# A change to a kernel

A Trainium2 kernel in raw Bass. Each change is traced through the code before it is run; then its result is given, and at the end why.

## The inputs

From the reference program:

~~~python
kernel_name = 'mk_seq_postln_d2_jaxref_r4_2f2ebc'
~~~

The reference program's inputs, by name, type and shape:

~~~text
L0_attn_x: float32 [8, 512, 256]
L0_attn_past_kv: float32 [16, 16, 16]
L0_attn_W_qkv: float32 [256, 768]
L0_attn_gn_weight: float32 [16]
L0_attn_gn_bias: float32 [16]
L0_ffn_W_fc: float32 [1024, 256]
L0_ffn_ln_w: float32 [1024]
L0_ffn_ln_b: float32 [1024]
L0_ffn_W_proj: float32 [256, 1024]
L1_attn_Wq: float32 [256, 256]
L1_attn_Wk: float32 [256, 256]
L1_attn_Wv: float32 [256, 256]
L1_attn_lambda_params: float32 [4]
L1_attn_g1: float32 [256]
L1_attn_g2: float32 [16]
L1_attn_g3: float32 [256]
L1_attn_W1: float32 [256, 256]
L1_attn_W2: float32 [256, 256]
L1_ffn_w_router: float32 [256, 8]
L1_ffn_wi: float32 [8, 256, 1024]
L1_ffn_wo: float32 [8, 1024, 256]
~~~

## The kernel

This version passes the check below. Parts that the changes do not touch are left out, as marked.

~~~python
from contextlib import ExitStack
import numpy as np
import concourse.bass as bass
from concourse import mybir
F32 = mybir.dt.float32
F32R = mybir.dt.float32r
BF16 = mybir.dt.bfloat16
I32 = mybir.dt.int32
U32 = mybir.dt.uint32
ALU = mybir.AluOpType
ACT = mybir.ActivationFunctionType
AX = mybir.AxisListType
P = 128
BATCH, SEQ, DIM = 8, 512, 256
TOKENS = BATCH * SEQ
TILES = TOKENS // P
TPB = SEQ // P
KD = DIM // P
HEADS, HD = 16, 16
HPK = P // HD
HID = 1024
NH = HID // P
LN_EPS = 1e-5
# ... lines 24 to 29 left out
GROUPS = UNIT // P
HALF = 64
RING = 3
RUN = 4
ROWS4 = DIM // RUN
EXPERTS, CAP, TOPK, MGROUPS = 8, 160, 2, 2
TPG = TILES // MGROUPS
# ... lines 37 to 43 stand in the diff
    gamma = 1.0 - 2.0 ** (-5.0 - np.arange(HEADS, dtype=np.float64))
    p = np.arange(P)
    parts = {}
# ... lines 47 to 61 left out
    parts["first"] = np.tile(EXPERTS - np.arange(EXPERTS), (P, 1))
    parts["firsthalf"] = (p % HD < HD // 2).astype(np.float64)[:, None]
    parts["sums"] = np.stack([(p // 32 % 2 == k) / (32.0 * HID) for k in range(2)], 1)
    parts["rmseps"] = np.full((P, 1), RMS_EPS)
# ... lines 66 to 72 stand in the diff
    at, where = 0, {}
    for name, a in parts.items():
        where[name] = (at, a.shape[1])
        at += a.shape[1]
    return np.concatenate([a for a in parts.values()], 1).astype(np.float32), where
LAYER0_CONSTS = ("block", "decay", "qdecay", "kdecay", "tiledecay", "even", "odd")
# ... lines 79 to 81 left out
class Signal:
    def __init__(self, net, ctx, name, head=0):
        self.sem = ctx.enter_context(net.nc.semaphore(name))
        self.head = head
        net.signals.append(self.sem)
        if head:
            net.nc.sync.sem_inc(self.sem, head)
    def after(self, count):
        return count + self.head
class Steps:
    def __init__(self, sem):
        self.sem, self.base, self.k = sem, 0, 0
    def done(self, more=0):
        self.k += more
        return self.base + self.k
    def enter(self, i, per):
        self.entry, self.per = self.base + self.k, per
        self.base, self.k = self.entry + i * per, 0
    def leave(self, times):
        assert self.k == self.per, (self.k, self.per)
        self.base, self.k = self.entry + times * self.per, 0
class Net:
    def __init__(self, nc, ctx, args):
        self.nc, self.args, self.ctx = nc, args, ctx
        self.sb = lambda name, shape, dt=F32: ctx.enter_context(nc.sbuf_tensor(name, shape, dt))
        self.passed = ctx.enter_context(nc.semaphore("passed"))
        self.passed_act = ctx.enter_context(nc.semaphore("passed_act"))
        self.passed_pool = ctx.enter_context(nc.semaphore("passed_pool"))
        self.x_res = self.sb("x_res", [P, TILES, DIM])
        self.w1T = self.sb("w1T", [P, KD, DIM])
        self.w2T = self.sb("w2T", [P, KD, DIM])
# ... lines 113 to 122 stand in the diff
        for name, (at, n) in WHERE.items():
# ... lines 124 to 140 left out
        self.signals = []
        self.par_in, self.g_in, self.wr_in = (Signal(self, ctx, n) for n in ("par_in", "g_in", "wr_in"))
        self.signals = []
# ... lines 144 to 146 left out
def retention(net, ctx):
    nc, a = net.nc, net.args
    def sb(name, shape, dt=F32):
        return ctx.enter_context(nc.sbuf_tensor("r_" + name, shape, dt))
# ... lines 151 to 157 stand in the diff
    rT, yT, square = sb("rT", [P, KD, SEQ]), sb("yT", [P, KD, SEQ]), sb("square", [P, P])
    xin = [sb(f"xin{i}", [P, DIM]) for i in range(4)]
    two = range(2)
# ... lines 161 to 191 left out
    xT_ready = sig("xT_ready")
# ... lines 193 to 217 left out
    rstd_ready = sig("rstd_ready")
# ... lines 219 to 225 stand in the diff
        with sp.Fori(0, BATCH) as b:
            for t in range(TPB):
                sp.wait_ge(x_turned.sem, x_turned.after(b * TPB + (t + 1 - 4)))
                sp.wait_ge(x_kept.sem, x_kept.after(b * TPB + (t + 1 - 4)))
                sp.dma_start(xin[t][:, :], x_rows[bass.ds(b * TPB + t, 1), :, :].rearrange("a p d -> (a p) d"))\
                    .then_inc(x_in[t].sem, 16)
    @block.gpsimd
    def _(pool):
# ... lines 234 to 250 left out
        steps = Steps(pool_step.sem)
# ... lines 252 to 469 left out
        steps = Steps(dve_step.sem)
# ... lines 471 to 516 left out
        scale, shift, tmp = (gaff[:, j, :] for j in range(3))
# ... lines 518 to 539 left out
        def add_rows(b, t):
            i = b * TPB + t
            dve.wait_ge(back_made.sem, back_made.after(i + 1))
            dve.wait_ge(x_kept.sem, x_kept.after(i + 1))
            dve.tensor_tensor(y1[t][:, :], pB[t % 2], flat(i), ALU.add).then_inc(back_taken.sem, 1)
            dve.wait_ge(back_taken.sem, back_taken.after(i + 1))
            dve.bn_stats(bst[:, t, :], y1[t][:, :]).then_inc(steps.sem, 1)
            dve.wait_ge(steps.sem, steps.done(1))
            dve.sem_inc(net.passed, 1)
            dve.bn_aggr(mv[:, t, :], bst[:, t, :]).then_inc(mv_ready.sem, 1)
        def norm_rows(b, t):
            i = b * TPB + t
            dve.wait_ge(rstd_ready.sem, rstd_ready.after(i + 1))
            dve.tensor_scalar(flat(i), y1[t][:, :], mv[:, t, 0:1], rstd[:, t:t + 1], ALU.subtract, ALU.mult)
# ... lines 554 to 585 left out
def rstd_of(pool, steps, out, var, eps, net, scale=1.0):
    pool.sem_inc(net.passed_pool, 1)
    pool.tensor_scalar(out, var, scale, eps, ALU.mult, ALU.add).then_inc(steps.sem, 1)
    pool.wait_ge(steps.sem, steps.done(1))
    return pool.tensor_tensor(out, out, net.table["minushalf"][:, 0:out.shape[1]], ALU.pow)
def batches(eng, body, steps=None, per=0):
# ... lines 592 to 602 left out
class Phase:
    def __init__(self, net, ctx, prefix):
        self.net, self.ctx, self.prefix = net, ctx, prefix
    def sb(self, name, shape, dt=F32):
        return self.ctx.enter_context(self.net.nc.sbuf_tensor(f"{self.prefix}_{name}", shape, dt))
# ... lines 608 to 614 stand in the diff
    raw_fc = ph.sb("raw_fc", [P, NH, DIM])
    raw_pj = ph.sb("raw_pj", [P, KD, HID])
# ... lines 617 to 628 left out
    sums, total, quant, turned, taken, step = (ph.sig(n) for n in ("sums", "total", "quant", "turned", "taken", "step"))
# ... lines 630 to 632 left out
        banks.append(([(sq[n], m, k) for k in range(KD) for m in range(KD)], dst))
# ... lines 634 to 647 left out
    block = ctx.enter_context(nc.Block())
# ... lines 649 to 666 left out
        for dst, src in ((net.gnw, "L0_attn_gn_weight"), (net.gnb, "L0_attn_gn_bias")):
# ... lines 668 to 679 left out
    def _(act):
        for n in range(SQUARES):
            dst = banks[n][1]
            act.wait_ge(turned.sem, turned.after(n + 1))
            nc.scalar.activation(dst, shaped(bank_of(n), dst), ACT.Copy).then_inc(taken_act.sem, 1)
    @block.vector
    def _(dve):
        steps = Steps(step.sem)
# ... lines 688 to 701 left out
        for j, raw in enumerate((raw_fc, raw_pj)):
# ... lines 703 to 727 left out
        for n, (blocks, _) in enumerate(banks):
# ... lines 729 to 746 left out
def ternary_ffn(net, ctx):
    nc = net.nc
    ph = Phase(net, ctx, "f")
    two, four = range(2), range(4)
# ... lines 751 to 754 left out
# ... lines 755 to 761 stand in the diff
    pS = ph.ps("pS", [P, SEQ])
    pB = pS[:, 0:TPB * 2].rearrange("p (t s) -> p t s", s=2)
    turned, xh_ready, xl_ready = (ph.sig(n) for n in ("turned", "xh_ready", "xl_ready"))
    up_made, gelued, high, split, squared = ph.sig("up_made"), ph.sig("gelued", 2), ph.sig("high"), ph.sig("split", NH), ph.sig("squared")
    down_made, y_taken = ph.sig("down_made", 4), ph.sig("y_taken", 2 * TPB)
    summed, sums_kept, sums_made, sums_taken = ph.sig("summed", 2), ph.sig("sums_kept"), ph.sig("sums_made"), ph.sig("sums_taken")
# ... lines 768 to 783 stand in the diff
# ... lines 784 to 786 left out
            mm.then_inc(turned.sem, 1)
# ... lines 788 to 876 left out
    def _(pool):
        steps = Steps(pool_step.sem)
        def inner(b):
            pool.wait_ge(var_ready.sem, var_ready.after(b + 1))
            rstd_of(pool, steps, rs[:, :], var[:, :], LN_EPS, net).then_inc(rs_ready.sem, 1)
        def outer(b):
            pool.wait_ge(rows_ready.sem, rows_ready.after(b + 1))
            rstd_of(pool, steps, yrs[:, :], ymv[:, :, 1], LN_EPS, net).then_inc(yrs_ready.sem, 1)
            pool.wait_ge(yrs_ready.sem, yrs_ready.after(b + 1))
            mean_square = net.q_rs[:, b * TPB:(b + 1) * TPB]
            pool.tensor_tensor(mean_square, yrs[:, :], yrs[:, :], ALU.mult).then_inc(steps.sem, 1)
            pool.wait_ge(steps.sem, steps.done(1))
            pool.tensor_tensor(mean_square, mean_square, ymv[:, :, 1], ALU.mult).then_inc(steps.sem, 1)
            pool.wait_ge(steps.sem, steps.done(1))
            rstd_of(pool, steps, mean_square, mean_square, RMS_EPS, net).then_inc(q_rs_ready.sem, 1)
        for b in range(BATCH):
            inner(b)
            outer(b)
# ... lines 895 to 901 stand in the diff
        def low_part(b, c):
            n = NH * b + c
            dve.wait_ge(high.sem, high.after(n + 1))
# ... lines 905 to 941 left out
        def norm(b):
            dve.wait_ge(yrs_ready.sem, yrs_ready.after(b + 1))
            for t in range(TPB):
                ins = dve.tensor_scalar(net.x_res[:, b * TPB + t, :], y[:, t, :], ymv[:, t, 0:1], yrs[:, t:t + 1], ALU.subtract, ALU.mult)
            ins.then_inc(steps.sem, 1)
            dve.wait_ge(steps.sem, steps.done(1))
# ... lines 948 to 968 left out
def attention_inputs(net, ctx):
    nc, a = net.nc, net.args
    ph = Phase(net, ctx, "q")
    two = range(2)
    held = lambda name, shape, dt=F32: net.projections.enter_context(nc.sbuf_tensor(name, shape, dt))
    net.ring = [held(f"t_ring{i}", [P, GROUPS * HEADS // RUN, HALF * RUN]) for i in range(RING)]
    net.q = [held(f"t_q{i}", [P, HEADS, HALF]) for i in two]
    own, net.signals = net.signals, []
    net.ring_zeroed = Signal(net, net.projections, "ring_zeroed")
    net.ring_in = [Signal(net, net.projections, f"ring_in{i}") for i in range(RING)]
    net.q_in = [Signal(net, net.projections, f"q_in{i}") for i in two]
    net.signals = own
# ... lines 981 to 992 left out
# ... lines 993 to 1006 stand in the diff
        for b in range(BATCH):
            for n in range(3):
                sp.wait_ge(item_ready.sem, item_ready.after(ITEMS * b + KD * (n + 1)))
                if n == 0:
                    sp.dma_start(net.q_dram[:, b * SEQ:(b + 1) * SEQ].rearrange("(k p) t -> p k t", p=P), res_q).then_inc(stored[n].sem, 16)
# ... lines 1012 to 1087 left out
        steps = Steps(step.sem)
# ... lines 1089 to 1091 left out
        def norm(b, p):
            if not isinstance(b, int) or b >= 2:
                dve.wait_ge(turned.sem, turned.after(b - 1))
                dve.sem_inc(net.passed, 1)
            for t in range(TPB):
                ins = dve.tensor_scalar(xn[p][:, t, :], tile_of(net, b * TPB + t), net.q_rs[:, bass.ds(b * TPB + t, 1)], None, ALU.mult)
            ins.then_inc(xn_ready.sem, 1)
# ... lines 1099 to 1137 left out
        first = (m // 2 * GROUPS + j) * P + m % 2 * HALF
        src = net.q_dram.rearrange("(h e) t -> e h t", e=HD)[:, :, first:first + HALF]
        sp.dma_start(net.q[m % 2][j * HD:(j + 1) * HD, :, :], src).then_inc(net.q_in[m % 2].sem, 16)
def load_diagonal(net, sp, part, m, i):
    runs = HEADS // RUN
    for j in range(GROUPS):
        first = ((m // 2 * GROUPS + j) * P + m % 2 * HALF) * RUN
        src = net.kv_dram[part].rearrange("(a p) t -> p a t", p=HD)[:, :, first:first + HALF * RUN]
# ... lines 1146 to 1150 left out
def per_token_attention(net, ctx):
    nc, a = net.nc, net.args
    ph = Phase(net, ctx, "t")
    two = range(2)
# ... lines 1155 to 1171 left out
        ph.sig(n, 4) for n in ("a_made", "a_taken", "t_made", "t_taken", "o_made", "o_taken", "u_made", "u_taken"))
    w_made, w_squared, w_scaled, summed = (ph.sig(n, 2) for n in ("w_made", "w_squared", "w_scaled", "summed"))
# ... lines 1174 to 1180 stand in the diff
        for m in range(1, CHUNKS):
            if m >= 2:
                sp.wait_ge(a_made.sem, a_made.after(SETS * (m - 1)))
                load_queries(net, sp, m)
                sp.wait_ge(o_made.sem, o_made.after(SETS * (m - 1)))
                load_keys(net, sp, m)
            sp.wait_ge(a_made.sem, a_made.after(SETS * m))
            load_values(net, sp, m)
    @block.tensor
    def _(pe):
# ... lines 1191 to 1295 left out
        steps = Steps(step.sem)
# ... lines 1297 to 1372 left out
def attention_mlp_and_route(net, ctx):
    nc, a = net.nc, net.args
    ph = Phase(net, ctx, "m")
    net.wi = [net.sb(f"wi{i}", [P, KD, HID]) for i in range(2)]
    net.wo = [net.sb(f"wo{i}", [P, NH, DIM]) for i in range(2)]
    own, net.signals = net.signals, []
# ... lines 1379 to 1384 stand in the diff
    ac = ph.sb("ac", [P, TPB, DIM])
# ... lines 1386 to 1390 left out
    yst, ymv, yrs = ph.sb("yst", [P, TPB, 6]), ph.sb("ymv", [P, TPB, 2]), ph.sb("yrs", [P, TPB])
# ... lines 1392 to 1397 left out
    copied, turned, aT_ready = (ph.sig(n) for n in ("copied", "turned", "aT_ready"))
    h_made, gelued, y_made, y_taken = ph.sig("h_made"), ph.sig("gelued"), ph.sig("y_made", 2), ph.sig("y_taken", 2)
    s_ready, mv_ready, yrs_ready, xn_ready = (ph.sig(n) for n in ("s_ready", "mv_ready", "yrs_ready", "xn_ready"))
    z_turned, xT_ready, l_made, l_taken = ph.sig("z_turned", 2), ph.sig("xT_ready", 1), ph.sig("l_made", 1), ph.sig("l_taken", 1)
    step, pool_step = ph.sig("step"), ph.sig("pool_step")
    lg = net.lg
    pr, s8, tmp = ph.sb("pr", [P, TILES, EXPERTS]), ph.sb("s8", [P, TILES, EXPERTS]), ph.sb("tmp", [P, TILES, EXPERTS])
    m1 = ph.sb("m1", [P, TILES])
# ... lines 1406 to 1413 stand in the diff
    slots, sources = (route[:, at - KEPT:at - KEPT + n] for at, n in (WHERE["slots"], WHERE["sources"]))
# ... lines 1415 to 1420 stand in the diff
        body(0, False, True)
        with eng.Fori(1, GB) as b:
# ... lines 1423 to 1425 left out
            if steps:
# ... lines 1427 to 1444 stand in the diff
        def base(b):
            pool.wait_ge(y_taken.sem, y_taken.after(2 * b))
            pool.sem_inc(net.passed_pool, 1)
# ... lines 1448 to 1465 left out
    def _(pe):
# ... lines 1467 to 1509 left out
        def count(g, kept):
            pe.wait_ge(mask_ready.sem, mask_ready.after(g + 1))
            pe.wait_ge(l_taken.sem, l_taken.after(kept))
            chosen = mask[:, g, :, :, :].rearrange("p k t e -> p (k t) e")
            pe.matmul(pC, tri[:, :], chosen.rearrange("p n e -> p (n e)"), start=True, stop=False, skip_group_check=True)
            for n in range(PAIRS - 1):
                behind = PAIRS - 1 - n
# ... lines 1517 to 1519 left out
        def ids(g):
            if g == 0:
                pe.wait_ge(xT_ready.sem, xT_ready.after(2 * BATCH))
            pe.wait_ge(given_ready.sem, given_ready.after(g + 1))
            for n in range(PAIRS):
# ... lines 1525 to 1532 stand in the diff
                turn_x(b - 1, 0)
            if behind:
# ... lines 1535 to 1554 left out
    def _(act):
# ... lines 1556 to 1594 left out
        all_batches(act, body)
# ... lines 1596 to 1601 stand in the diff
        def rows(b):
# ... lines 1603 to 1616 left out
        def norm(b):
            dve.wait_ge(yrs_ready.sem, yrs_ready.after(b + 1))
            dve.wait_ge(z_turned.sem, z_turned.after(2 * b))
            for t in range(TPB):
                ins = dve.tensor_scalar(xn[:, t, :], y[:, t, :], ymv[:, t, 0:1], yrs[:, t:t + 1], ALU.subtract, ALU.mult)
            ins.then_inc(xn_ready.sem, 1)
            for t in range(TPB):
                ins = dve.tensor_scalar(tile_of(net, b * TPB + t), y[:, t, :], ymv[:, t, 0:1], yrs[:, t:t + 1], ALU.subtract, ALU.mult)
            ins.then_inc(x_kept.sem, 1)
            dve.wait_ge(x_kept.sem, x_kept.after(b + 1))
# ... lines 1627 to 1629 left out
        def choose(g):
# ... lines 1631 to 1646 left out
            for k in range(TOPK):
# ... lines 1648 to 1658 left out
                if k < TOPK - 1:
                    dve.scalar_tensor_tensor(out=prg, in0=chosen, scalar=-2.0, in1=prg, op0=ALU.mult, op1=ALU.add).then_inc(steps.sem, 1)
                    dve.wait_ge(steps.sem, steps.done(1))
            dve.sem_inc(mask_ready.sem, 1)
        def give(g):
# ... lines 1664 to 1670 stand in the diff
                .then_inc(p_taken.sem, 1)
            dve.wait_ge(p_taken.sem, p_taken.after(g + 1))
# ... lines 1673 to 1694 stand in the diff
            dve.wait_ge(steps.sem, steps.done(1))
            dve.tensor_copy(net.y_id[:, g, :], idf[:, 1, 0, :])
            dve.tensor_copy(net.y_id[mine, 2, :], idf[mine, 1, 1, :]).then_inc(steps.sem, 1)
# ... lines 1698 to 1707 left out
        for src, dst in ((net.table["tri"], tri), (net.table["ones"], ones)):
# ... lines 1709 to 1717 left out
# ... lines 1718 to 1723 stand in the diff
    sp.dma_start(net.wo[p][:, :, :], a["L1_ffn_wo"][bass.ds(e, 1), :, :].rearrange("a (k p) n -> p (a k) n", p=P)).then_inc(net.w_in[p].sem, 16)
def fetch_rows(net, pool, e, r):
    n = RTILES[r][1]
# ... lines 1727 to 1739 stand in the diff
    yo = [ph.sb(f"yo{i}", [P, 3, DIM]) for i in two]
# ... lines 1741 to 1750 stand in the diff
    def in_pairs(eng, body, steps=None, per=0):
        with eng.Fori(0, EXPERTS // 2 - 1) as i:
# ... lines 1753 to 1756 left out
            if steps:
# ... lines 1758 to 1770 stand in the diff
            if r == 1:
                pool.wait_ge(d_dve.sem, d_dve.after(e + 1))
# ... lines 1773 to 1793 stand in the diff
# ... lines 1794 to 1796 left out
            for k in range(KD):
                for r, (r0, n) in enumerate(RTILES):
# ... lines 1799 to 1805 stand in the diff
                    pe.wait_ge(h_split.sem, h_split.after(NH * e + c - 3))
                terms = [(w, x, k) for w, x in ((wih, xh), (wih, xl), (wil, xh)) for k in range(KD)]
                for j, (w, x, k) in enumerate(terms):
                    mm = pe.matmul(pH[c % 4][:, :], w[:, k, c * P:(c + 1) * P], x[p][:, k, :], start=(j == 0), stop=(j == len(terms) - 1))
# ... lines 1810 to 1816 stand in the diff
                    pe.wait_ge(d_act.sem, d_act.after(2 * e + 1))
                elif later(e, 1):
                    if r == 0:
                        pe.wait_ge(d_act.sem, d_act.after(2 * e))
                    else:
                        pe.wait_ge(d_dve.sem, d_dve.after(e))
                terms = [(h, w, c) for h, w in ((hh, woh), (hh, wol), (hl, woh)) for c in range(NH)]
                for j, (h, w, c) in enumerate(terms):
# ... lines 1825 to 1830 stand in the diff
        def wi_part(e, p):
            act.wait_ge(w_in[p].sem, w_in[p].after(16 * (e - p) + 32))
            if later(e, 1):
                act.wait_ge(h_made.sem, h_made.after(NH * e))
            nc.scalar.activation(wih[:, :, :], wi[p][:, :, :], ACT.Copy).then_inc(wi_high.sem, 1)
        def wo_part(e, p):
            if later(e, 1):
                act.wait_ge(d_made.sem, d_made.after(3 * e))
            nc.scalar.activation(woh[:, :, :], wo[p][:, :, :], ACT.Copy).then_inc(wo_high.sem, 1)
        def body(e, p, behind):
            if later(e, 1):
                act.wait_ge(d_made.sem, d_made.after(3 * e))
            for c in range(NH):
                act.wait_ge(h_made.sem, h_made.after(NH * e + c + 1))
# ... lines 1845 to 1867 stand in the diff
            for k in range(KD):
                ins = dve.tensor_copy(xh[p][:, k, :], pX[k][:, :])
            ins.then_inc(step.sem, 1)
            dve.wait_ge(step.sem, step.after(e + 1))
# ... lines 1872 to 1874 left out
        def body(e, p, behind):
            for c in range(NH):
                dve.wait_ge(h_high.sem, h_high.after(NH * e + c + 1))
                dve.scalar_tensor_tensor(out=hl[:, c, :], in0=pH[c % 4][:, :], scalar=0.0, in1=hh[:, c, :],
                                         op0=ALU.max, op1=ALU.subtract).then_inc(h_split.sem, 1)
                if c == 3 and later(e, 1):
                    wo_part(e, p)
# ... lines 1882 to 1981 stand in the diff
            with ExitStack() as ctx:
                done = ctx.enter_context(nc.semaphore("shown"))
                block = ctx.enter_context(nc.Block())
                src = net.att_res if shown == "att" else net.x_res
                @block.sync
                def _(sp):
                    sp.dma_start(out.rearrange("b (t p) d -> p (b t) d", p=P), src[:, :, :]).then_inc(done, 16)
                    sp.wait_ge(done, 16)
# ... lines 1990 to 2003 left out
~~~

## The check

Each version is built for the chip and then run in the instruction-level simulator with its race detector on. The run must end, and the outputs must be finite and agree with the reference within bounds. A version can fail by a data race, a semaphore race, a deadlock, NaN or inf, wrong values, a read of memory that it has not written, or a refusal by the build. The simulator fills memory that was never written with NaN and refuses most reads of bytes that still belong to an earlier tile. The race detector takes semaphore waits and drains, with what follows from them, as order. Queue order serves between TensorE's matmuls and transposes, except in the row-tile case below; on another engine it does not order a compute instruction's write after an earlier compute instruction's read, whatever the distance. It also counts as data races, when nothing orders them, two engines on one PSUM bank and 32-partition quadrant, reads included; two matmuls from different row tiles of one tiling mode into one bank and quadrant; and two Pool instructions in which different Q7 cores both read or both write the same 16 partitions, the cores being counted from each operand's start partition. A wait on an engine's compute instruction covers its earlier compute instructions. Most reads of SBUF or PSUM bytes last written under another tensor's name are refused, padding included.

## Change 1, to the kernel above

~~~diff
--- before.py
+++ after.py
@@ -37,7 +37,8 @@
 ROWS = MGROUPS * CAP
 SLOTS = EXPERTS * ROWS
 RTILES = [(0, 128), (128, 128), (256, 64)]
-NOWHERE = TOPK * TOKENS
+NOWHERE = TOKENS
+WORDS = 6
 SPARE = CAP - P
 PAIRS = TOPK * TPG
 def constant_table(names, of_them):
@@ -66,7 +67,7 @@
     parts["minushalf"] = np.full((P, HEADS), -0.5)
     parts["slots"] = np.tile(np.arange(CAP) + 1, (P, 1))
     group, k, t = np.meshgrid(np.arange(MGROUPS), np.arange(TOPK), np.arange(TPG), indexing="ij")
-    of_tile = np.stack([0 * t, (group * TPG + t) * P, k * TOKENS - NOWHERE], -1)
+    of_tile = np.stack([0 * t, (group * TPG + t) * P, 0 * t - NOWHERE], -1)
     of_row = np.array([1, 0, 0])
     parts["sources"] = of_tile.reshape(1, -1) + p[:, None] * np.tile(of_row, TOPK * MGROUPS * TPG)[None, :]
     parts = {name: a for name, a in parts.items() if (name in names) == of_them}
@@ -113,10 +114,11 @@
         self.q_dram = nc.dram_tensor("q_dram", [DIM, TOKENS], F32).ap()
         self.kv_dram = nc.dram_tensor("kv_dram", [2, ROWS4, TOKENS * RUN], F32).ap()
         self.x_dram = nc.dram_tensor("x_dram", [TOKENS, DIM], F32).ap()
-        self.y_dram = nc.dram_tensor("y_dram", [TOPK * TOKENS, DIM], F32).ap()
+        self.sum_dram = nc.dram_tensor("sum_dram", [TOKENS, DIM], F32).ap()
         self.att_res = self.sb("att_res", [P, TILES, DIM])
         self.lg = self.sb("lg", [P, TILES, EXPERTS])
         self.gates = self.sb("gates", [P, TOPK, TILES])
+        self.slot_gate = self.sb("slot_gate", [P, 3, EXPERTS])
         self.x_id, self.y_id = self.sb("x_id", [P, 3, EXPERTS], U32), self.sb("y_id", [P, 3, EXPERTS], U32)
         self.const = self.sb("const", [P, KEPT])
         self.table = {}
@@ -151,7 +153,7 @@
     def ps(name, shape):
         return ctx.enter_context(nc.psum_tensor("r_" + name, shape, F32))
     def sig(name, head=0):
-        return Signal(net, ctx, "r_" + name, head)
+        return Signal(net, net.short, "r_" + name, head)
     w, pkv_raw, w_in = net.w, net.pkv_raw, net.w0_in
     pkv = sb("pkv", [P, KD, P])
     gnw, gnb, gn_in = net.gnw, net.gnb, net.gn_in
@@ -219,7 +221,6 @@
     pool_step = sig("pool_step")
     dve_step = sig("dve_step")
     x_rows = a["L0_attn_x"].rearrange("b (t p) d -> (b t) p d", p=P)
-    nc.all_engine_barrier()
     block = ctx.enter_context(nc.Block())
     @block.sync
     def _(sp):
@@ -608,7 +609,7 @@
     def ps(self, name, shape):
         return self.ctx.enter_context(self.net.nc.psum_tensor(f"{self.prefix}_{name}", shape, F32))
     def sig(self, name, head=0):
-        return Signal(self.net, self.ctx, f"{self.prefix}_{name}", head)
+        return Signal(self.net, self.net.short, f"{self.prefix}_{name}", head)
 def prepare(net, ctx):
     nc, a = net.nc, net.args
     ph = Phase(net, ctx, "w")
@@ -755,7 +756,6 @@
     y, xb = ph.sb("y", [P, TPB, DIM]), ph.sb("xb", [P, TPB, DIM])
     both, var, rs, shift = ph.sb("both", [P, TPB, 2]), ph.sb("var", [P, TPB]), ph.sb("rs", [P, TPB]), ph.sb("shift", [P, TPB])
     yst, ymv, yrs = ph.sb("yst", [P, TPB, 6]), ph.sb("ymv", [P, TPB, 2]), ph.sb("yrs", [P, TPB])
-    zero_row, zero_ready, zeroed = ph.sb("zero_row", [P, DIM]), ph.sig("zero_ready"), ph.sig("zeroed")
     pX = ph.ps("pX", [P, SEQ])
     pH = [ph.ps(f"pH{i}", [P, SEQ]) for i in two]
     pY = [[ph.ps(f"pY{i}{h}", [P, 2, DIM]) for h in two] for i in two]
@@ -768,16 +768,7 @@
     var_ready, rs_ready, rows_ready, yrs_ready = (ph.sig(n) for n in ("var_ready", "rs_ready", "rows_ready", "yrs_ready"))
     q_rs_ready = ph.sig("q_rs_ready", 1)
     step, pool_step = ph.sig("step"), ph.sig("pool_step")
-    nc.all_engine_barrier()
     block = ctx.enter_context(nc.Block())
-    @block.sync
-    def _(sp):
-        sp.wait_ge(zero_ready.sem, zero_ready.after(1))
-        y_rows = net.y_dram.rearrange("(q a p) d -> q p a d", p=P, q=4)
-        for q in range(4):
-            sp.dma_start(y_rows[q], zero_row[:, :].rearrange("p (a d) -> p a d", a=1).broadcast_to([P, TOPK * TILES // 4, DIM]))\
-                .then_inc(zeroed.sem, 16)
-        sp.wait_ge(zeroed.sem, zeroed.after(64))
     @block.tensor
     def _(pe):
         def turn(b, k):
@@ -895,7 +886,6 @@
     @block.vector
     def _(dve):
         steps = Steps(step.sem)
-        dve.memset(zero_row[:, :], 0.0).then_inc(zero_ready.sem, 1)
         def low(b, k):
             dve.wait_ge(xh_ready.sem, xh_ready.after(2 * b + k + 1))
             dve.tensor_tensor(xl[b % 2][:, k, :], pX[:, :], xh[b % 2][:, k, :], ALU.subtract).then_inc(xl_ready.sem, 1)
@@ -993,14 +983,13 @@
     pE = [ph.ps(f"pE{i}", [P, SEQ]) for i in range(4)]
     pV = [ph.ps(f"pV{i}", [P, SEQ]) for i in two]
     lam_ready, exp_lam = (ph.sig(n) for n in ("lam_ready", "exp_lam"))
-    xn_ready, turned, xT_ready = (ph.sig(n, 1) for n in ("xn_ready", "turned", "xT_ready"))
+    xn_ready, turned, xT_ready = (ph.sig(n) for n in ("xn_ready", "turned", "xT_ready"))
     e_made, e_taken, v_made = ph.sig("e_made"), ph.sig("e_taken", 4), ph.sig("v_made")
     item_ready = ph.sig("item_ready", 6)
     stored = [ph.sig(f"stored{n}", 16) for n in range(3)]
     step, nothing_ready = ph.sig("step"), ph.sig("nothing_ready")
     nothing = ph.sb("nothing", [P, 1])
     ITEMS = 3 * KD
-    nc.all_engine_barrier()
     block = ctx.enter_context(nc.Block())
     @block.sync
     def _(sp):
@@ -1174,7 +1163,6 @@
     root_ready, scaled, es_ready, er_ready, done = (ph.sig(n) for n in ("root_ready", "scaled", "es_ready", "er_ready", "done"))
     row_squared, step = ph.sig("row_squared"), ph.sig("step")
     att = net.att_res
-    nc.all_engine_barrier()
     block = ctx.enter_context(nc.Block())
     @block.sync
     def _(sp):
@@ -1379,6 +1367,9 @@
     net.w_in = [Signal(net, net.ctx, f"w_in{i}") for i in range(2)]
     net.xr = [net.sb(f"xr{i}", [P, 3, DIM]) for i in range(2)]
     net.x_in = [Signal(net, net.ctx, f"x_in{i}") for i in range(2)]
+    net.wih, net.wil = (net.sb(n, [P, KD, HID], F32R) for n in ("wih", "wil"))
+    net.woh, net.wol = (net.sb(n, [P, NH, DIM], F32R) for n in ("woh", "wol"))
+    net.w_split = Signal(net, net.ctx, "w_split")
     net.signals = own
     two = range(2)
     wr = net.wr
@@ -1406,8 +1397,9 @@
     big = [P, MGROUPS, TOPK, TPG, EXPERTS]
     mask, pos = ph.sb("mask", big, BF16), ph.sb("pos", [P, PAIRS, EXPERTS])
     posk = ph.sb("posk", [P, MGROUPS, PAIRS])
-    hot = [ph.sb(f"hot{g}", [P, PAIRS, CAP], BF16) for g in two]
-    given = ph.sb("given", [P, MGROUPS, PAIRS, 3, EXPERTS], BF16)
+    hot = ph.sb("hot", [P, PAIRS, CAP], BF16)
+    given = ph.sb("given", [P, MGROUPS, PAIRS, WORDS, EXPERTS], BF16)
+    gate_parts, gate_rest = ph.sb("gate_parts", [P, 3, PAIRS], BF16), ph.sb("gate_rest", [P, PAIRS])
     tri, ones = ph.sb("tri", [P, P], BF16), ph.sb("ones", [P, P], BF16)
     idf = ph.sb("idf", [P, 2, 2, EXPERTS])
     route, route_in = ph.sb("route", [P, CONSTS.shape[1] - KEPT]), ph.sig("route_in")
@@ -1415,6 +1407,7 @@
     pI = [pZ, pX[:, 0, :]]
     shifted, exped, mask_ready, p_made, p_taken = (ph.sig(n) for n in ("shifted", "exped", "mask_ready", "p_made", "p_taken"))
     given_ready, hot_ready, ids_made, x_id_ready = (ph.sig(n) for n in ("given_ready", "hot_ready", "ids_made", "x_id_ready"))
+    w_high, sum_out = ph.sig("w_high"), ph.sig("sum_out")
     x_kept, x_out, tables_ready = ph.sig("x_kept"), ph.sig("x_out"), ph.sig("tables_ready")
     GB = BATCH // MGROUPS
     def all_batches(eng, body, steps=None, per=0):
@@ -1427,18 +1420,19 @@
                 steps.leave(GB - 1)
         for b in range(GB, BATCH):
             body(b, True, b < BATCH - 1)
-    nc.all_engine_barrier()
-    block = ctx.enter_context(nc.Block())
+    block = ctx.enter_context(nc.Block(no_gpsimd_drain=True))
     @block.sync
     def _(sp):
         for e in range(2):
             load_expert(net, sp, e, e)
         sp.dma_start(route[:, :], a["consts"][:, KEPT:]).then_inc(route_in.sem, 16)
-        x_rows = net.x_dram.rearrange("(b t p) d -> b p t d", p=P, t=TPB)
+        x_rows, sum_rows = (d.rearrange("(b t p) d -> b p t d", p=P, t=TPB) for d in (net.x_dram, net.sum_dram))
         for b in range(BATCH):
             sp.wait_ge(x_kept.sem, x_kept.after(b + 1))
             sp.dma_start(x_rows[b], net.x_res[:, b * TPB:(b + 1) * TPB, :]).then_inc(x_out.sem, 16)
+            sp.dma_start(sum_rows[b], net.x_res[:, b * TPB:(b + 1) * TPB, :]).then_inc(sum_out.sem, 16)
         sp.wait_ge(x_out.sem, x_out.after(16 * BATCH))
+        sp.wait_ge(sum_out.sem, sum_out.after(16 * BATCH))
     @block.gpsimd
     def _(pool):
         steps = Steps(pool_step.sem)
@@ -1525,8 +1519,8 @@
                 if n % 8 == 0:
                     pe.wait_ge(hot_ready.sem, hot_ready.after(4 * g + n // 8 + 1))
                 what = given[:, g, n, :, :].rearrange("p v e -> p (v e)")
-                pe.matmul(pI[g][:, 0:24], hot[g][:, n, 0:P], what, start=(n == 0), stop=(n == PAIRS - 1), skip_group_check=True)
-                mm = pe.matmul(pI[g][:, 24:48], hot[g][:, n, SPARE:CAP], what, start=False, stop=(n == PAIRS - 1), skip_group_check=True)
+                pe.matmul(pI[g][:, 0:WORDS * EXPERTS], hot[:, n, 0:P], what, start=(n == 0), stop=(n == PAIRS - 1), skip_group_check=True)
+                mm = pe.matmul(pI[g][:, WORDS * EXPERTS:2 * WORDS * EXPERTS], hot[:, n, SPARE:CAP], what, start=False, stop=(n == PAIRS - 1), skip_group_check=True)
             mm.then_inc(ids_made.sem, 1)
         def body(b, before, behind):
             if before:
@@ -1596,6 +1590,9 @@
         take_x(BATCH - 1, 0)
         take_x(BATCH - 1, 1)
         exp(1)
+        act.wait_ge(net.w_in[0].sem, net.w_in[0].after(32))
+        nc.scalar.activation(net.wih[:, :, :], net.wi[0][:, :, :], ACT.Copy).then_inc(w_high.sem, 1)
+        nc.scalar.activation(net.woh[:, :, :], net.wo[0][:, :, :], ACT.Copy).then_inc(w_high.sem, 1)
     @block.vector
     def _(dve):
         steps = Steps(step.sem)
@@ -1664,7 +1661,21 @@
             chosen = mask[:, g, :, :, :].rearrange("p k t (a e) -> p (k t) a e", a=1).broadcast_to([P, PAIRS, 3, EXPERTS])
             what = sources[:, g * PAIRS * 3:(g + 1) * PAIRS * 3].rearrange("p (n v a) -> p n v a", v=3, a=1)
             dve.wait_ge(mask_ready.sem, mask_ready.after(g + 1))
-            dve.tensor_tensor(given[:, g, :, :, :], chosen, what.broadcast_to([P, PAIRS, 3, EXPERTS]), ALU.mult).then_inc(given_ready.sem, 1)
+            dve.tensor_tensor(given[:, g, :, 0:3, :], chosen, what.broadcast_to([P, PAIRS, 3, EXPERTS]), ALU.mult)
+            gate = net.gates[:, :, g * TPG:(g + 1) * TPG]
+            rest = gate_rest[:, :].rearrange("p (k t) -> p k t", k=TOPK)
+            parts = [gate_parts[:, i, :].rearrange("p (k t) -> p k t", k=TOPK) for i in range(3)]
+            dve.tensor_copy(parts[0], gate).then_inc(steps.sem, 1)
+            dve.wait_ge(steps.sem, steps.done(1))
+            dve.tensor_tensor(rest, gate, parts[0], ALU.subtract).then_inc(steps.sem, 1)
+            dve.wait_ge(steps.sem, steps.done(1))
+            dve.tensor_copy(parts[1], rest).then_inc(steps.sem, 1)
+            dve.wait_ge(steps.sem, steps.done(1))
+            dve.tensor_tensor(parts[2], rest, parts[1], ALU.subtract).then_inc(steps.sem, 1)
+            dve.wait_ge(steps.sem, steps.done(1))
+            each = gate_parts[:, :, :].rearrange("p v (n a) -> p n v a", a=1).broadcast_to([P, PAIRS, 3, EXPERTS])
+            dve.tensor_tensor(given[:, g, :, 3:6, :], chosen, each, ALU.mult).then_inc(given_ready.sem, 1)
+            dve.wait_ge(given_ready.sem, given_ready.after(g + 1))
         def place(g):
             dve.wait_ge(p_made.sem, p_made.after(g + 1))
             dve.tensor_tensor(pos[:, :, :].rearrange("p n e -> p (n e)"), pC, mask[:, g, :, :, :].rearrange("p k t e -> p (k t e)"), ALU.mult)\
@@ -1673,22 +1684,27 @@
             dve.tensor_reduce(posk[:, g, :], pos[:, :, :], AX.X, ALU.add).then_inc(steps.sem, 1)
             dve.wait_ge(steps.sem, steps.done(1))
         def one_hot(g):
+            if g:
+                dve.wait_ge(ids_made.sem, ids_made.after(g))
             numbers = slots.rearrange("p (a c) -> p a c", a=1).broadcast_to([P, 8, CAP])
             for q in range(4):
                 places = posk[:, g, 8 * q:8 * q + 8].rearrange("p (n a) -> p n a", a=1).broadcast_to([P, 8, CAP])
-                dve.tensor_tensor(hot[g][:, 8 * q:8 * q + 8, :], numbers, places, ALU.is_equal).then_inc(hot_ready.sem, 1)
+                dve.tensor_tensor(hot[:, 8 * q:8 * q + 8, :], numbers, places, ALU.is_equal).then_inc(hot_ready.sem, 1)
         def keep_ids(g):
             dve.wait_ge(ids_made.sem, ids_made.after(g + 1))
             last = slice(P - SPARE, P)
             mine = slice(g * SPARE, (g + 1) * SPARE)
-            each = [(pI[g][:, 24 * i:24 * i + 24].rearrange("p (v e) -> p e v", v=3), i) for i in two]
+            words = WORDS * EXPERTS
+            each = [(pI[g][:, words * i:words * (i + 1)].rearrange("p (v e) -> p e v", v=WORDS), i) for i in two]
             dve.tensor_reduce(idf[:, 0, 0, :], each[0][0][:, :, 0:2], AX.X, ALU.add)
             dve.tensor_reduce(idf[mine, 0, 1, :], each[1][0][last, :, 0:2], AX.X, ALU.add).then_inc(steps.sem, 1)
             dve.wait_ge(steps.sem, steps.done(1))
             dve.tensor_copy(net.x_id[:, g, :], idf[:, 0, 0, :])
             dve.tensor_copy(net.x_id[mine, 2, :], idf[mine, 0, 1, :]).then_inc(x_id_ready.sem, 1)
-            dve.tensor_reduce(idf[:, 1, 0, :], each[0][0], AX.X, ALU.add)
-            dve.tensor_reduce(idf[mine, 1, 1, :], each[1][0][last, :, :], AX.X, ALU.add).then_inc(steps.sem, 1)
+            dve.tensor_reduce(idf[:, 1, 0, :], each[0][0][:, :, 0:3], AX.X, ALU.add)
+            dve.tensor_reduce(idf[mine, 1, 1, :], each[1][0][last, :, 0:3], AX.X, ALU.add).then_inc(steps.sem, 1)
+            dve.tensor_reduce(net.slot_gate[:, g, :], each[0][0][:, :, 3:6], AX.X, ALU.add)
+            dve.tensor_reduce(net.slot_gate[mine, 2, :], each[1][0][last, :, 3:6], AX.X, ALU.add)
             dve.wait_ge(steps.sem, steps.done(1))
             dve.tensor_scalar(idf[:, 1, 0, :], idf[:, 1, 0, :], float(NOWHERE), None, ALU.add)
             dve.tensor_scalar(idf[mine, 1, 1, :], idf[mine, 1, 1, :], float(NOWHERE), None, ALU.add).then_inc(steps.sem, 1)
@@ -1718,6 +1734,9 @@
         place(1)
         one_hot(1)
         keep_ids(1)
+        for n, (low, raw, high) in enumerate(((net.wil, net.wi[0], net.wih), (net.wol, net.wo[0], net.woh))):
+            dve.wait_ge(w_high.sem, w_high.after(n + 1))
+            dve.tensor_tensor(low[:, :, :], raw[:, :, :], high[:, :, :], ALU.subtract).then_inc(net.w_split.sem, 1)
 def load_expert(net, sp, e, p):
     a = net.args
     sp.dma_start(net.wi[p][:, :, :], a["L1_ffn_wi"][bass.ds(e, 1), :, :].rearrange("a (k p) n -> p (a k) n", p=P)).then_inc(net.w_in[p].sem, 16)
@@ -1727,13 +1746,12 @@
     pool.indirect_dma_start(net.xr[e % 2][0:n, r, :], None, net.x_dram[:, :],
                             bass.IndirectOffsetOnAxis(ap=net.x_id[0:n, r, e:e + 1], axis=0),
                             bounds_check=TOKENS - 1, oob_is_err=False).then_inc(net.x_in[e % 2].sem, 16)
-def experts(net, ctx):
+def experts_and_sum(net, ctx):
     nc = net.nc
     ph = Phase(net, ctx, "e")
     two = range(2)
     wi, wo, w_in = net.wi, net.wo, net.w_in
-    wih, wil = (ph.sb(n, [P, KD, HID], F32R) for n in ("wih", "wil"))
-    woh, wol = (ph.sb(n, [P, NH, DIM], F32R) for n in ("woh", "wol"))
+    wih, wil, woh, wol = net.wih, net.wil, net.woh, net.wol
     xr, x_in = net.xr, net.x_in
     xh, xl = ([ph.sb(f"{n}{i}", [P, KD, ROWS], F32R) for i in two] for n in ("xh", "xl"))
     hh, hl = (ph.sb(n, [P, NH, ROWS], F32R) for n in ("hh", "hl"))
@@ -1741,10 +1759,19 @@
     pX = [ph.ps(f"pX{k}", [P, ROWS]) for k in range(KD)]
     pH = [ph.ps(f"pH{i}", [P, ROWS]) for i in range(4)]
     pD = [ph.ps(f"pD{i}", [P, DIM]) for i in two]
+    stats, mean_var, root = ph.sb("stats", [P, TILES, 6]), ph.sb("mean_var", [P, TILES, 2]), ph.sb("root", [P, TILES])
+    sum_in = [ph.sig(f"sum_in{b}") for b in range(BATCH)]
+    mean_var_ready, root_ready, normed, out_stored, pool_step, dve_step = (
+        ph.sig(n) for n in ("mean_var_ready", "root_ready", "normed", "out_stored", "pool_step", "dve_step"))
+    sum_rows = net.sum_dram.rearrange("(b t p) d -> b p t d", p=P, t=TPB)
+    out_rows = net.out.rearrange("b (t p) d -> b p t d", p=P)
+    def of(b):
+        return slice(b * TPB, (b + 1) * TPB)
     stored, yo_free = [ph.sig(f"stored{i}") for i in two], ph.sig("yo_free", 2)
     turned, x_split, h_made, h_high, h_split, d_made, d_act, d_dve = (
         ph.sig(n, 3) for n in ("turned", "x_split", "h_made", "h_high", "h_split", "d_made", "d_act", "d_dve"))
-    wi_high, wi_split, wo_high, wo_split, step = (ph.sig(n) for n in ("wi_high", "wi_split", "wo_high", "wo_split", "step"))
+    wi_high, wi_split, wo_high, wo_split = (ph.sig(n, 1) for n in ("wi_high", "wi_split", "wo_high", "wo_split"))
+    step = ph.sig("step")
     DTILES = RTILES
     def later(i, n):
         return not isinstance(i, int) or i >= n
@@ -1758,13 +1785,20 @@
                 steps.leave(EXPERTS // 2 - 1)
         body(EXPERTS - 2, 0, True)
         body(EXPERTS - 1, 1, False)
-    nc.all_engine_barrier()
     block = ctx.enter_context(nc.Block())
     @block.sync
     def _(sp):
         for e in range(2, EXPERTS):
             sp.wait_ge(d_made.sem, d_made.after(3 * (e - 1)))
             load_expert(net, sp, e, e % 2)
+        for p in two:
+            sp.wait_ge(stored[p].sem, stored[p].after(48 * EXPERTS // 2))
+        for b in range(BATCH):
+            sp.dma_start(net.x_res[:, of(b), :], sum_rows[b]).then_inc(sum_in[b].sem, 16)
+        for b in range(BATCH):
+            sp.wait_ge(normed.sem, normed.after(b + 1))
+            sp.dma_start(out_rows[b], net.att_res[:, of(b), :]).then_inc(out_stored.sem, 16)
+        sp.wait_ge(out_stored.sem, out_stored.after(16 * BATCH))
     @block.gpsimd
     def _(pool):
         def send_rows(e, r):
@@ -1773,21 +1807,24 @@
             else:
                 pool.wait_ge(d_act.sem, d_act.after(2 * e + 1 + r // 2))
             n = RTILES[r][1]
-            pool.indirect_dma_start(net.y_dram[:, :], bass.IndirectOffsetOnAxis(ap=net.y_id[0:n, r, e:e + 1], axis=0),
-                                    yo[e % 2][0:n, r, :], None, bounds_check=TOPK * TOKENS - 1, oob_is_err=False)\
+            pool.indirect_dma_start(net.sum_dram[:, :], bass.IndirectOffsetOnAxis(ap=net.y_id[0:n, r, e:e + 1], axis=0),
+                                    yo[e % 2][0:n, r, :], None, bounds_check=TOKENS - 1, oob_is_err=False,
+                                    compute_op=ALU.add)\
                 .then_inc(stored[e % 2].sem, 16)
         for e in range(EXPERTS):
             if e + 2 < EXPERTS:
                 pool.wait_ge(turned.sem, turned.after(e + 1))
                 for r in range(3):
                     fetch_rows(net, pool, e + 2, r)
-            if e >= 2:
-                pool.wait_ge(stored[e % 2].sem, stored[e % 2].after(48 * (e // 2)))
+            if e:
+                pool.wait_ge(stored[1 - e % 2].sem, stored[1 - e % 2].after(48 * ((e + 1) // 2)))
                 pool.sem_inc(yo_free.sem, 1)
             for r in range(3):
                 send_rows(e, r)
-        for p in two:
-            pool.wait_ge(stored[p].sem, stored[p].after(48 * EXPERTS // 2))
+        steps = Steps(pool_step.sem)
+        for b in range(BATCH):
+            pool.wait_ge(mean_var_ready.sem, mean_var_ready.after(b + 1))
+            rstd_of(pool, steps, root[:, of(b)], mean_var[:, of(b), 1], LN_EPS, net).then_inc(root_ready.sem, 1)
     @block.tensor
     def _(pe):
         def front(e, p):
@@ -1799,7 +1836,7 @@
                     mm = pe.transpose(pX[k][:, r0:r0 + n], xr[p][0:n, r, k * P:(k + 1) * P], net.table["ident"][0:n, 0:n])
             mm.then_inc(turned.sem, 1)
         def body(e, p, behind):
-            pe.wait_ge(wi_split.sem, wi_split.after(e + 1))
+            pe.wait_ge(wi_split.sem, wi_split.after(e))
             pe.wait_ge(x_split.sem, x_split.after(e + 1))
             for c in range(NH):
                 if later(e, 1) or c >= 4:
@@ -1810,7 +1847,7 @@
                 mm.then_inc(h_made.sem, 1)
             if behind:
                 front(e + 1, 1 - p)
-            pe.wait_ge(wo_split.sem, wo_split.after(e + 1))
+            pe.wait_ge(wo_split.sem, wo_split.after(e))
             pe.wait_ge(h_split.sem, h_split.after(NH * (e + 1)))
             for r, (c0, n) in enumerate(DTILES):
                 if r == 2:
@@ -1825,6 +1862,7 @@
                     mm = pe.matmul(pD[r % 2][0:n, :], h[:, c, c0:c0 + n], w[:, c, :], start=(j == 0), stop=(j == len(terms) - 1))
                 mm.then_inc(d_made.sem, 1)
         front(0, 0)
+        pe.wait_ge(net.w_split.sem, net.w_split.after(2))
         in_pairs(pe, body)
     @block.scalar
     def _(act):
@@ -1845,23 +1883,21 @@
                 nc.scalar.activation(hh[:, c, :], pH[c % 4][:, :], ACT.Relu).then_inc(h_high.sem, 1)
             if behind:
                 wi_part(e + 1, 1 - p)
-            act.wait_ge(yo_free.sem, yo_free.after(e + 1 - 2))
+            act.wait_ge(yo_free.sem, yo_free.after(e - 1))
             for r in (0, 2):
                 n = DTILES[r][1]
                 act.wait_ge(d_made.sem, d_made.after(3 * e + r + 1))
-                nc.scalar.activation(yo[p][0:n, r, :], pD[0][0:n, :], ACT.Copy).then_inc(d_act.sem, 1)
+                nc.scalar.activation(yo[p][0:n, r, :], pD[0][0:n, :], ACT.Copy, scale=net.slot_gate[0:n, r, bass.ds(e, 1)]).then_inc(d_act.sem, 1)
             if behind:
                 wo_part(e + 1, 1 - p)
-        wi_part(0, 0)
-        wo_part(0, 0)
         in_pairs(act, body)
     @block.vector
     def _(dve):
         def wi_part(e, p):
-            dve.wait_ge(wi_high.sem, wi_high.after(e + 1))
+            dve.wait_ge(wi_high.sem, wi_high.after(e))
             dve.tensor_tensor(wil[:, :, :], wi[p][:, :, :], wih[:, :, :], ALU.subtract).then_inc(wi_split.sem, 1)
         def wo_part(e, p):
-            dve.wait_ge(wo_high.sem, wo_high.after(e + 1))
+            dve.wait_ge(wo_high.sem, wo_high.after(e))
             dve.tensor_tensor(wol[:, :, :], wo[p][:, :, :], woh[:, :, :], ALU.subtract).then_inc(wo_split.sem, 1)
         def front(e, p):
             dve.wait_ge(turned.sem, turned.after(e + 1))
@@ -1882,100 +1918,59 @@
             if behind:
                 front(e + 1, 1 - p)
                 wi_part(e + 1, 1 - p)
-            dve.wait_ge(yo_free.sem, yo_free.after(e + 1 - 2))
+            dve.wait_ge(yo_free.sem, yo_free.after(e - 1))
             dve.wait_ge(d_made.sem, d_made.after(3 * e + 2))
-            dve.tensor_copy(yo[p][:, 1, :], pD[1][:, :]).then_inc(d_dve.sem, 1)
-        wi_part(0, 0)
-        wo_part(0, 0)
+            dve.tensor_scalar(yo[p][:, 1, :], pD[1][:, :], net.slot_gate[:, 1, bass.ds(e, 1)], None, ALU.mult).then_inc(d_dve.sem, 1)
         front(0, 0)
         in_pairs(dve, body)
-def combine(net, ctx):
-    nc = net.nc
-    ph = Phase(net, ctx, "c")
-    AHEAD = 3
-    ya = [ph.sb(f"ya{i}", [P, TOPK, TPB, DIM]) for i in range(AHEAD)]
-    y, yo = ([ph.sb(f"{n}{i}", [P, TPB, DIM]) for i in range(2)] for n in ("y", "yo"))
-    yst, ymv, yrs = ([ph.sb(f"{n}{i}", [P, TPB, w]) for i in range(2)] for n, w in (("yst", 6), ("ymv", 2), ("yrs", 1)))
-    y_in = [ph.sig(f"y_in{i}") for i in range(AHEAD)]
-    stored = [ph.sig(f"stored{i}") for i in range(2)]
-    ya_used, ymv_ready, yrs_ready, normed, step, pool_step = (
-        ph.sig(n) for n in ("ya_used", "ymv_ready", "yrs_ready", "normed", "step", "pool_step"))
-    out_rows = net.out.rearrange("b (t p) d -> b p t d", p=P)
-    y_rows = net.y_dram.rearrange("(k b t p) d -> k b p t d", k=TOPK, b=BATCH, p=P)
-    nc.all_engine_barrier()
-    block = ctx.enter_context(nc.Block())
-    @block.gpsimd
-    def _(pool):
-        steps = Steps(pool_step.sem)
-        for b in range(BATCH):
-            pool.wait_ge(ymv_ready.sem, ymv_ready.after(b + 1))
-            rstd_of(pool, steps, yrs[b % 2][:, :, 0], ymv[b % 2][:, :, 1], LN_EPS, net).then_inc(yrs_ready.sem, 1)
-    @block.vector
-    def _(dve):
-        steps = Steps(step.sem)
-        def add_rows(b):
-            dve.wait_ge(y_in[b % AHEAD].sem, y_in[b % AHEAD].after(32 * (b // AHEAD + 1)))
-            if b >= 2:
-                dve.wait_ge(normed.sem, normed.after(b - 1))
-            for k in range(TOPK):
-                for t in range(TPB):
-                    i = b * TPB + t
-                    src = y[b % 2][:, t, :] if k else net.x_res[:, i, :]
-                    ins = dve.scalar_tensor_tensor(out=y[b % 2][:, t, :], in0=ya[b % AHEAD][:, k, t, :], scalar=net.gates[:, k, i:i + 1],
-                                                   in1=src, op0=ALU.mult, op1=ALU.add)
-                ins.then_inc(steps.sem, 1)
-                dve.wait_ge(steps.sem, steps.done(1))
-            dve.sem_inc(ya_used.sem, 1)
-            for t in range(TPB):
-                ins = dve.bn_stats(yst[b % 2][:, t, :], y[b % 2][:, t, :])
+        steps = Steps(dve_step.sem)
+        def measure(b):
+            dve.wait_ge(sum_in[b].sem, sum_in[b].after(16))
+            for t in range(b * TPB, (b + 1) * TPB):
+                ins = dve.bn_stats(stats[:, t, :], net.x_res[:, t, :])
             ins.then_inc(steps.sem, 1)
             dve.wait_ge(steps.sem, steps.done(1))
-            for t in range(TPB):
-                ins = dve.bn_aggr(ymv[b % 2][:, t, :], yst[b % 2][:, t, :])
-            ins.then_inc(ymv_ready.sem, 1)
-        def norm_rows(b):
-            dve.wait_ge(yrs_ready.sem, yrs_ready.after(b + 1))
-            if b >= 2:
-                dve.wait_ge(stored[b % 2].sem, stored[b % 2].after(16 * (b // 2)))
-            for t in range(TPB):
-                ins = dve.tensor_scalar(yo[b % 2][:, t, :], y[b % 2][:, t, :], ymv[b % 2][:, t, 0:1], yrs[b % 2][:, t, :], ALU.subtract, ALU.mult)
+            for t in range(b * TPB, (b + 1) * TPB):
+                ins = dve.bn_aggr(mean_var[:, t, :], stats[:, t, :])
+            ins.then_inc(mean_var_ready.sem, 1)
+        def norm(b):
+            dve.wait_ge(root_ready.sem, root_ready.after(b + 1))
+            for t in range(b * TPB, (b + 1) * TPB):
+                ins = dve.tensor_scalar(net.att_res[:, t, :], net.x_res[:, t, :], mean_var[:, t, 0:1], root[:, t:t + 1], ALU.subtract, ALU.mult)
             ins.then_inc(normed.sem, 1)
         for b in range(BATCH):
-            add_rows(b)
+            measure(b)
             if b:
-                norm_rows(b - 1)
-        norm_rows(BATCH - 1)
-    @block.sync
-    def _(sp):
-        def fetch(b):
-            for k in range(TOPK):
-                sp.dma_start(ya[b % AHEAD][:, k, :, :], y_rows[k, b]).then_inc(y_in[b % AHEAD].sem, 16)
-        for b in range(AHEAD):
-            fetch(b)
-        for b in range(BATCH):
-            if b + AHEAD < BATCH:
-                sp.wait_ge(ya_used.sem, ya_used.after(b + 1))
-                fetch(b + AHEAD)
-            sp.wait_ge(normed.sem, normed.after(b + 1))
-            sp.dma_start(out_rows[b], yo[b % 2][:, :, :]).then_inc(stored[b % 2].sem, 16)
-        for st in stored:
-            sp.wait_ge(st.sem, st.after(16 * BATCH // 2))
-PHASES = [prepare, retention, ternary_ffn, attention_inputs, per_token_attention, attention_mlp_and_route, experts, combine]
+                norm(b - 1)
+        norm(BATCH - 1)
+PHASES = [prepare, retention, ternary_ffn, attention_inputs, per_token_attention, attention_mlp_and_route, experts_and_sum]
 FINAL = True
+def neighbours(numbers):
+    runs = []
+    for n in sorted(numbers):
+        if runs and runs[-1][1] == n:
+            runs[-1][1] = n + 1
+        else:
+            runs.append([n, n + 1])
+    return runs
 def program(nc, args, out, phases=len(PHASES), shown=False):
     with ExitStack() as whole:
         net = Net(nc, whole, args)
         net.out = out
+        before = ExitStack()
         for phase in PHASES[:phases]:
-            net.signals = []
+            net.signals, net.short = [], ExitStack()
             with ExitStack() as ctx:
                 phase(net, ctx)
             if phase is ternary_ffn:
                 net.layer0.close()
             if phase is per_token_attention:
                 net.projections.close()
-            for sem in net.signals:
-                nc.sync.sem_clear(sem)
+            before.close()
+            before = net.short
+            for first, behind in neighbours(sem.num for sem in net.signals):
+                nc.sync.sem_clear(range(first, behind))
+        before.close()
         net.layer0.close()
         net.projections.close()
         if shown:
~~~

### Trace

1. Hunks in order.
- Constants: `NOWHERE` 8192→4096, `WORDS = 6`; the third source word is now -4096 for both k.
- Net: `y_dram` becomes `sum_dram` [4096,256]; `slot_gate` [P,3,8] is new.
- `sig` in every phase takes its semaphore from `net.short`; from retention on, the barriers before the Blocks go.
- ternary_ffn: `zero_row` and its DMAs go.
- attention_inputs: three heads go from 1 to 0.
- attention_mlp_and_route: `wih/wil/woh/wol` and `w_split` are held outside the phase; one `hot`; `given` has six words; `gate_parts`, `gate_rest`, a second store of x, `no_gpsimd_drain=True`, and the weight split of expert 0.
- experts_and_sum: accumulating scatter, gate scaling at evacuation, `yo_free` moved, final norm merged in; combine goes.
- program: range clears, semaphores held one phase longer.

2. Semaphore life. After phase k, `before.close()` frees the numbers of k-1, then `before = net.short` holds those of k, and sync clears k. Of the numbers that `net.short` holds, phase k+1 can therefore reuse only those of k-1 or earlier, cleared by sync before it entered block k. Can a clear meet a wait? Block k's end lies between the clear of k-1 and any engine's use in k+1, and phase k+1 never touches the numbers that `net.short` holds for k. `neighbours([4,5,7])` gives [4,6),[7,8), half-open, so no foreign number is cleared. The ordering rests on the Block's end joining the engines, as the sync-only clears already required.

3. Heads without a barrier. Can a real increment meet a wait meant for the head? `wi_split` has head 1; PE at e=0 waits for 1. DVE's first increment needs `wi_high` 2, which needs ACT after `h_made.after(8)`, which needs PE past that wait. `wo_split`: the first DVE increment is in body(1), again after PE's. `yo_free` head 2: ACT waits 1 at e=0, 2 at e=1; Pool's first increment needs expert 0 stored, so the head came first. In retention, sync itself added the head before its own wait. Each checked head is ahead of the first real increment by dependence.

4. Heads dropped in attention_inputs: `norm` waits `turned.after(b - 1)` only when b is a register or ≥ 2. A register b of 1 would wait for 0, correct for the first use of the second `xn`. Other waits on these three are left out.

5. Ids. Token 4095 has words 127, 3968, -4096; 3968 = 31·128 is exact in bf16. Sum -1, plus 4096 gives 4095. An empty slot gives 4096, beyond `bounds_check=TOKENS - 1`, and is skipped. Both k now address the token's own row.

6. PSUM in `ids`: columns 0:48 start=True, 48:96 start=False. The first clears the bank's written bits, so the second overwrites and then accumulates, as the Trainium skill's PSUM page gives for disjoint columns. `pI[1]` is `pX[:, 0, :]`; the declared widths of it and `pZ` are left out, and 96 fp32 are 384 bytes, far under a bank.

7. `give(g)`: parts[0]=bf16(gate), rest=gate-parts[0], parts[1]=bf16(rest), parts[2]=rest-parts[1]; every read follows a `steps` wait. Three 8-bit pieces cover an fp32 mantissa. `n` runs (k t), the same as the mask's. `given` 0:3 is covered by the later `given_ready` increment. give(1) rewrites `gate_parts` after the added `given_ready` wait. Does DVE finish `net.gates` before this? The writes are in lines left out, before `mask_ready` or elsewhere; not settled by printed code.

8. Single `hot`: one_hot(1) waits `ids_made.after(1)`. Could this circle? ids(0) needs xT_ready 16, given_ready 1, hot_ready 1 to 4; none comes from one_hot(1). place(1) needs count(1), which does not need hot. No cycle in what is printed.

9. `slot_gate`: r=0,1 on all partitions; r=2 on 0:32 for g=0 and 32:64 for g=1, so 64 rows are written before n=64 is read. Words 3:6 of [p,e,v] reduce to [p,e]. The reduces have no increment, but later DVE increments (`w_split` at the end) cover them. One PSUM input each: legal. The PE reuse of `pZ`, if any, lies in omitted lines.

10. Expert 0 weights: ACT waits `w_in[0]` 32, writes wih, woh; DVE waits `w_high` 1, 2; PE waits `w_split` 2. Expert 1: ACT `wi_part(1)` waits h_made 8 before overwriting wih; DVE waits wi_high.after(1); PE waits wi_split.after(1)=2. Expert 7: after(7)=8, head plus seven. Loading expert 2 into wi[0]/wo[0] waits for expert 0's three down products, after w_split.

11. Pool stores. e=1 waits stored[0] ≥ 48; e=2 stored[1] ≥ 48; e=3 stored[0] ≥ 96; e=7 stored[0] ≥ 192. Experts are therefore serialised, which the DMA page demands for accumulates on the same bytes. Within an expert the three scatters hold different tokens: a token picks an expert once and has one slot. `yo_free` at ACT e=2 needs 3 = 2+1, given when expert 0 is stored; e=7 needs 8 = 2+6, the sixth after expert 5. yo[p] is free. ADD from GpSimd is the SWDGE form, as required. Fetches read `x_dram`, not the summed tensor.

12. Could the wait at e=1 deadlock? It needs expert 0's down products and their evacuation, whose `yo_free` waits are met by the head. Pool's fetch for expert e+2 comes before it, on `turned.after(e+1)`. No circle.

13. Tail: sync waits stored 192 and 192, reads `sum_dram` into x_res (old readers `x_out`, `sum_out` waited), one semaphore per batch. bn_stats → steps → bn_aggr → mean_var_ready → Pool → root_ready → norm into att_res → normed → store. All waited; out_stored 128.

14. `no_gpsimd_drain`: Pool's last work is the fetches on `x_in`, held outside the phase and not cleared; PE's front waits are partly left out. Pool computes are waited on by DVE via `yrs_ready`.

15. Space: the move brings 32 KiB into the routing phase, beside wi/wo 32, x_res 32, att_res 32, xr 6; hot shrinks by 10 and given grows 3. The total cannot be formed. The experts phase gains little.

16. Weighing: no fault follows from printed lines. The riskiest new access is the accumulate into `sum_dram`, closed by `pool.wait_ge(stored[1 - e % 2].sem, ...)`. Remaining doubts are the hidden `gates` writes, space, and semaphore reuse without barriers. The forecast is a pass.

Verdict before the run: it passes the check (chance of passing: 74 in 100).

### Result

The version failed with a semaphore race.

~~~text
SemaphoreRace: PE (I-10427) waits for semaphore $144 e_wo_split >= 1, which can be met by SP (I-8902) (incremented it to 1) and also by DVE (I-10057) (incremented it to 2): on hardware the wait may pass after either.
~~~

## Trying a fix

PE waits for `e_wo_split >= 1`, the `wo_split.after(e)` of expert 0 with the new head 1. SP's head gives 1, but DVE's increment to 2 can also meet the wait. Inside `Fori(0, EXPERTS // 2 - 1)` the number e is likely a register even for expert 0, so `later(e, 1)` is true and DVE runs `wo_part(0, 0)` at c == 3. Its `wo_high.after(e)` asks only for the head, so nothing puts that increment after PE's wait or SP's head. The earlier counts tolerated this surplus split; the new heads, with `after(e)`, expose it. A repair must leave one DVE increment per expert from 1 on, each behind ACT's new `woh`. Calling `wo_part(e + 1, 1 - p)` under `behind` does so, as `wi_part` already does; restoring the count would keep the redundant split.

~~~diff
--- before.py
+++ after.py
@@ -1914,6 +1914,4 @@
                 dve.scalar_tensor_tensor(out=hl[:, c, :], in0=pH[c % 4][:, :], scalar=0.0, in1=hh[:, c, :],
                                          op0=ALU.max, op1=ALU.subtract).then_inc(h_split.sem, 1)
-                if c == 3 and later(e, 1):
-                    wo_part(e, p)
             if behind:
                 front(e + 1, 1 - p)
@@ -1922,4 +1920,6 @@
             dve.wait_ge(d_made.sem, d_made.after(3 * e + 2))
             dve.tensor_scalar(yo[p][:, 1, :], pD[1][:, :], net.slot_gate[:, 1, bass.ds(e, 1)], None, ALU.mult).then_inc(d_dve.sem, 1)
+            if behind:
+                wo_part(e + 1, 1 - p)
         front(0, 0)
         in_pairs(dve, body)
~~~

DVE's first increment now needs `wo_high` 2, which ACT gives after expert 0's three down products, hence after PE's wait. Seven increments and the head make the 8 that expert 7 needs. DVE's new wait depends on down products whose `h_split` and earlier `d_dve` it has already supplied, so no circle forms. No space is added. The remaining risk is a second fault hidden behind this one, in the merged tail or the semaphore reuse. Chance of passing: 84 in 100.

The patched version passed the check.

The pass confirms that the call at c == 3 was the only source of this race, and bears out the guess at the left-out loop lines; the patched version was not run on a chip. The patch cures the fault. It moves a step: DVE now makes the next expert's `wol` before that expert's first `h_split`, instead of after the one at c == 3. "A repair must leave one DVE increment per expert from 1 on" is too strong: a `wo_split` without a head, with PE waiting for `wo_split.after(e + 1)` as before, would keep the increment at expert 0 and satisfy the rule too.

## Why change 1 failed

The check's semaphore-race rule decides: an increment that a wait did not count, and that could meet it in place of one it counted, must come after the wait, or after the increments that the wait counted. DVE's early increment needs from PE only `turned` and `h_made`, which PE gives before its `wo_split` wait. In the passing kernel `wo_split` had no head, so both early increments were DVE's, in order.

For this pair only the checker objects: DVE's repeat writes the same bytes, and PE also waits for `w_split` 2 and then `h_split.after(NH * (e + 1))`, a later increment from the same DVE queue. A chip run was not made.

The trace in hindsight. Step 3 went wrong: "`wo_split`: the first DVE increment is in body(1), again after PE's." It treated expert 0 as the Python integer 0, so that `later(0, 1)` would be false. The printed `with eng.Fori(0, EXPERTS // 2 - 1) as i:` with `body(EXPERTS - 2, 0, True)` leaves experts 0 to 5 to the loop, and `not isinstance(i, int)` makes `later` true in it. Its closing sentence, that each checked head comes first by dependence, therefore fails for `wo_split`. Its argument for `wi_split` holds, because that increment needs `wi_high` 2, which follows all eight `h_made` of expert 0.

Step 10 missed the same call: besides the routing phase's split, DVE splits `wo` of expert 0 again inside the loop. The count shows it: one head plus eight DVE increments reach 9, while PE's last wait is 8. In the patched version the total is 8.

The trace named no second fault, and the last run showed none.

To carry over. When a semaphore gains a head and the barrier behind it goes, trace the first trip with the loop index as a register, guards such as `later` included. Then check that each real increment which the head's first wait does not count is ordered after that wait or after the head itself.
